# A change to a kernel

A Trainium2 kernel in Tile for eight cores. Each change is traced through the code before it is run; then its result is given, and at the end why.

## The inputs

From the reference program:

~~~python
kernel_name = 'mk_decoder_preln_d1_seqx_r4_75b89a'
~~~

The reference program's inputs, by name, type and shape, before any split over the cores:

~~~text
x: bfloat16 [4, 512, 512]
ctx_1024: bfloat16 [4, 512, 256]
L0_attn_Wq: bfloat16 [512, 2048]
L0_attn_Wk: bfloat16 [512, 128]
L0_attn_Wv: bfloat16 [512, 128]
L0_attn_Wo: bfloat16 [2048, 512]
L0_xattn_in_proj_w: bfloat16 [512, 256]
L0_xattn_conv_w: bfloat16 [512, 1, 4]
L0_xattn_conv_b: bfloat16 [512]
L0_xattn_x_proj_w: bfloat16 [48, 512]
L0_xattn_dt_proj_w: bfloat16 [512, 16]
L0_xattn_dt_proj_b: bfloat16 [512]
L0_xattn_A_log: bfloat16 [512, 16]
L0_xattn_D: bfloat16 [512]
L0_ffn_gate_w: bfloat16 [32, 512]
L0_ffn_gate_bias: bfloat16 [32]
L0_ffn_fc1_w: bfloat16 [256, 512]
L0_ffn_fc2_w: bfloat16 [512, 256]
L0_ffn_w1: bfloat16 [32, 256, 256]
L0_ffn_w2: bfloat16 [32, 256, 256]
L0_ffn_shared_up_w: bfloat16 [1024, 512]
L0_ffn_shared_down_w: bfloat16 [512, 1024]
~~~

## The kernel

This version passes the check below. Parts that the changes do not touch are left out, as marked.

~~~python
from contextlib import ExitStack
import numpy as np
import ml_dtypes
import concourse.bass as bass
from concourse import mybir
from concourse.libnrt import get_dma_mask_from_physical, logical_to_physical_core_id
F32 = mybir.dt.float32
BF = mybir.dt.bfloat16
F16 = mybir.dt.float16
I32 = mybir.dt.int32
AF = mybir.ActivationFunctionType
ALU = mybir.AluOpType
PSUM = bass.MemoryType.PSUM
POOL = mybir.EngineType.Pool
PAIR = ("core_a", "core_b")
ALL = ("core_a", "core_b", "hbm")
SCALE = float(1.0 / np.sqrt(128.0))
def input_shard_spec():
    return {
        "x": (PAIR, None, None),
        "ctx_1024": (PAIR, None, None),
        "L0_ffn_w1": (ALL, None, None),
        "L0_ffn_w2": (ALL, None, None),
        "L0_ffn_shared_up_w": (ALL, None),
        "L0_ffn_shared_down_w": (None, ALL),
    }
def _route(arm, peer):
    src = arm.logical
    dst = src - src % 8 + peer
    ps = logical_to_physical_core_id(src)
    pd = logical_to_physical_core_id(dst)
    return pd % 8, arm.pa.rid, get_dma_mask_from_physical(ps, pd)
def _consts():
    eye = np.eye(128, dtype=np.float32)
    mk = np.zeros((2, 128, 2, 128), np.float32)
    mk[0, :, 0] = eye
    mk[1, :, 1] = eye
    ic = np.zeros((128, 160), np.float32)
    ic[:, 0:128] = eye
    for n in range(32):
        ic[16 + n, 128 + n] = 1
        ic[80 + n, 128 + n] = 1
    return mk, ic
def _sz(dt):
    return 4 if dt == F32 else 2
def kernel(tc, ins, outs):
    nc = tc.nc
# ... lines 48 to 50 left out
    W = {k.split("_", 2)[2] if k.startswith("L0_") else k: v for k, v in ins.items()}
# ... lines 52 to 58 left out
    with ExitStack() as st:
        P = st.enter_context(tc.tile_pool(name="P", bufs=1))
        PS = st.enter_context(tc.tile_pool(name="PS", bufs=1, space=PSUM))
        DR = st.enter_context(tc.tile_pool(name="DR", bufs=1, space=bass.MemoryType.DRAM))
        nm = [0]
        def T(shape, dt, name, off, bufs=1):
            return P.tile(shape, dt, name=name, tag=name, bufs=bufs, offset=off)
        class Region:
            def __init__(self, base, size):
                self.p, self.end = base, base + size
            def __call__(self, shape, dt, name, bufs=1):
                n = _sz(dt) * int(np.prod(shape[1:]))
                n = (n + 31) // 32 * 32
                off = self.p
                self.p += n * bufs
                assert self.p <= self.end, (name, self.p, self.end)
                if bufs > 1:
                    return lambda: T(shape, dt, name, off, bufs)
                return T(shape, dt, name, off)
        def ps(tag, bufs, shape=(128, 512), dt=F32):
            nm[0] += 1
            return PS.tile(list(shape), dt, name=f"{tag}{nm[0]}", tag=tag, bufs=bufs)
        K = 1024
        base = [0]
        def region(size):
            size = int(size)
            r = base[0]
            base[0] += size
            return r, size
        cst = region(106.75 * K)
        rW, rA, rE, rM, rD, rX = (region(k * K) for k in (16, 16, 27, 10, 24, 8))
        C = Region(*cst)
        every = C([128, 8, 5120], BF, "every")
        gpar = C([128, 2, 2, 128], F32, "gpar")
        xdr = C([112, 512], F32, "xdr")
        gath = nc.dram_tensor("gath", [2, 8, 128, 512], BF).ap()
# ... lines 95 to 102 left out
        def cnt(src, dst):
            return bin(get_dma_mask_from_physical(
                logical_to_physical_core_id(src), logical_to_physical_core_id(dst)
            )).count("1")
        def pair_send(dst, srcs, sem, lat):
            for arm in tc.SwitchCoreId([POOL], n=128):
                r = arm.logical % 8
                tp, rid, mask = _route(arm, r ^ 1)
                cc.remote_dma(
                    dst, srcs[r % 2], remote_sem=sem, pid=tp, routing_id=rid, dma_engine_mask=mask
                )
                cc.wait_inc(sem, cnt(arm.logical ^ 1, arm.logical), acquire=[dst], expected_ns=lat)
        A = Region(rD[0] + 4 * K, 28 * K)
        D = Region(*rD)
        xnT = D([128, 4, 512], F16, "xnT")
        inw = A([128, 2, 256], BF, "inw")
        ctx_sb = A([128, 4, 256], BF, "ctx_sb")
        idc = C([128, 160], BF, "idc")
        xs = C([128, 2, 2, 512], BF, "xs")
        cw = C([128, 2, 4], BF, "cw")
        cb = C([128, 2], BF, "cb")
        xpw = A([48, 2, 128], BF, "xpw")
        dtw = C([128, 2, 112], BF, "dtw")
        dtb = C([128, 2], BF, "dtb")
        dpar = C([128, 2], BF, "dpar")
        alog = C([128, 2, 16], BF, "alog")
        wk = A([128, 4, 128], BF, "wk")
        wv = A([128, 4, 128], BF, "wv")
        nc.vector.memset(dtw[:], 0.0)
        blocks = lambda k, pat: W[k].rearrange(pat, two=2, p=128)[own]
        nc.scalar.dma_start(out=ctx_sb[:], in_=ctx[0].rearrange("(b p) m -> p b m", p=128))
        nc.scalar.dma_start(out=idc[:], in_=nc.inline_tensor(ic_np.astype(bf), name="c_id")[:, :])
        nc.sync.dma_start(out=inw[:], in_=blocks("in_proj_w", "(j two p) d -> two p j d"))
        nc.sync.dma_start(out=cw[:], in_=blocks("conv_w", "(j two p) o t -> two p j (o t)"))
        xv = x[0].rearrange("(j two p) d -> p j two d", two=2, p=128)
        for j in range(2):
            nc.scalar.dma_start(out=xs[:, j], in_=xv[:, j])
        nc.sync.dma_start(out=xpw[:], in_=blocks("x_proj_w", "r (j two p) -> two r j p"))
        nc.sync.dma_start(out=alog[:], in_=blocks("A_log", "(j two p) n -> two p j n"))
        nc.sync.dma_start(out=cb[:], in_=blocks("conv_b", "(j two p) -> two p j"))
        nc.sync.dma_start(out=dtw[:, :, 0:16], in_=blocks("dt_proj_w", "(j two p) r -> two p j r"))
        nc.sync.dma_start(out=dtb[:], in_=blocks("dt_proj_b", "(j two p) -> two p j"))
        nc.sync.dma_start(out=dpar[:], in_=blocks("D", "(j two p) -> two p j"))
        nc.sync.dma_start(out=wk[:], in_=W["Wk"].rearrange("(k p) e -> p k e", p=128))
        nc.sync.dma_start(out=wv[:], in_=W["Wv"].rearrange("(k p) e -> p k e", p=128))
        w1n = T([128, 4, 2, 256], BF, "w1n", rA[0] + 8 * K)
        w2n = T([128, 4, 2, 256], BF, "w2n", rA[0] + 12 * K)
        upn = T([128, 4, 128], BF, "upn", rA[0] + 5 * K)
        dnn = T([128, 4, 128], BF, "dnn", rA[0] + 6 * K)
        xn = T([128, 4, 512], F16, "xn", rE[0] + 18 * K)
        gb = C([128, 32], BF, "gb")
        mk = C([128, 2, 128], F32, "mk")
        WQ = W["Wq"].rearrange("(k p) e -> p k e", p=128)
        def wload(name, slot, src):
            t = T([128, 4, 512], BF, name, slot)
            nc.sync.dma_start(out=t[:], in_=src)
            return t
        WO = W["Wo"].rearrange("(k p) e -> p k e", p=128)
        nc.sync.dma_start(out=w1n[:], in_=W["w1"].rearrange("e (a p) l -> p e a l", p=128))
        nc.sync.dma_start(out=w2n[:], in_=W["w2"].rearrange("e (a p) l -> p e a l", p=128))
        nc.sync.dma_start(out=upn[:], in_=W["shared_up_w"].rearrange("p (k d) -> p k d", k=4))
        nc.sync.dma_start(out=dnn[:], in_=W["shared_down_w"].rearrange("(k p) i -> p k i", p=128))
        wqs = [wload(f"wq{k}", rW[0] + 4 * K * k, WQ[:, :, 512 * k : 512 * (k + 1)]) for k in (0, 1)]
        nc.sync.dma_start(out=gb[:], in_=W["gate_bias"][:].unsqueeze(0).to_broadcast([128, 32]))
        nc.sync.dma_start(out=mk[:], in_=nc.inline_tensor(mk_np, name="c_mk")[own])
        fc1T = C([128, 4, 256], BF, "fc1T")
        fc2T = C([128, 2, 512], BF, "fc2T")
        gwT = C([128, 4, 32], BF, "gwT")
        xdp = T([112, 512], F32, "xdp", rW[0] + 8 * K)
        st.enter_context(tc.manual_schedule(engines={
            mybir.EngineType.PE, mybir.EngineType.Activation, mybir.EngineType.DVE, POOL,
            mybir.EngineType.SP,
        }))
        V = nc.vector
        warm = T([128, 512], BF, "warm", rM[0])
        V.memset(warm[:], 0.0)
        idb = idc[:, 0:128]
        idh = C([128, 128], F16, "idh")
        idf = C([128, 128], F32, "idf")
        cbf = C([128, 2], F32, "cbf")
        cwf = C([128, 2, 4], F32, "cwf")
        mhalf = C([128, 1], F32, "mhalf")
        V.memset(mhalf[:], -0.5)
        ctxT = A([128, 2, 512], BF, "ctxT")
        inT = A([128, 2, 256], BF, "inT")
        u = C([128, 2, 512], F32, "u")
        xh = A([128, 2, 515], BF, "xh")
        xl = A([128, 2, 515], BF, "xl")
        uh = A([128, 2, 512], BF, "uh")
        ul = A([128, 2, 512], BF, "ul")
        xpT = A([128, 2, 112], BF, "xpT")
        xd32 = A([112, 512], F32, "xd32")
        diag = A([128, 8, 128], BF, "diag")
        va = C([128, 4, 129], F16, "va")
        nc.gpsimd.memset(xh[:, :, 0:3], 0.0)
        nc.gpsimd.memset(xl[:, :, 0:3], 0.0)
        nc.gpsimd.memset(xpT[:], 0.0)
        nc.gpsimd.memset(va[:, :, 128:129], 1.0)
        def pe_busy(n):
            t = ps("y", 1)
            for _ in range(n):
                nc.tensor.matmul(t[:], lhsT=warm[:, 0:128], rhs=warm[:], start=True, stop=True)
        pe_busy(8)
        t = ps("m", 3, (128, 2, 512), BF)
        for m in range(2):
            for b in range(4):
                nc.tensor.transpose(
                    t[:, m, b * 128 : (b + 1) * 128], ctx_sb[:, b, m * 128 : (m + 1) * 128], idb
                )
        nc.scalar.copy(ctxT[:, 0], t[:, 0])
        V.tensor_copy(ctxT[:, 1], t[:, 1])
        t = ps("m", 3, (128, 2, 256), BF)
        for m in range(2):
            for b in range(2):
                nc.tensor.transpose(
                    t[:, m, b * 128 : (b + 1) * 128], inw[:, b, m * 128 : (m + 1) * 128], idb
                )
        V.tensor_copy(inT[:], t[:])
        pe_busy(4)
        xin = []
        for e in range(2):
            p = ps("bc", 2)
            xin.append(p)
            for k in range(2):
                nc.tensor.matmul(
                    p[:], lhsT=inT[:, k, e * 128 : (e + 1) * 128], rhs=ctxT[:, k, :],
                    start=(k == 0), stop=(k == 1),
                )
        V.tensor_copy(cwf[:], cw[:])
        nc.scalar.copy(xh[:, 0, 3:515], xin[0][:])
        nc.scalar.copy(xh[:, 1, 3:515], xin[1][:])
        for k in range(4):
            V.tensor_scalar(diag[:, k, :], idb, cwf[:, 0, k : k + 1], None, ALU.mult)
        nc.gpsimd.tensor_tensor(
            diag[:, 4:8], idb.unsqueeze(1).to_broadcast([128, 4, 128]),
            cwf[:, 1].unsqueeze(2).to_broadcast([128, 4, 128]), ALU.mult,
        )
        nc.gpsimd.tensor_copy(idf[:], idb)
        for e in range(2):
            V.tensor_tensor(xl[:, e, 3:515], xin[e][:], xh[:, e, 3:515], ALU.subtract)
        aexp = C([128, 2, 16], F32, "aexp")
        nc.scalar.activation(aexp[:], alog[:], AF.Exp)
        V.tensor_copy(cbf[:], cb[:])
        tx = ps("m", 3, (128, 2, 64), BF)
        for e in range(2):
            nc.tensor.transpose(tx[:, e, 0:48], xpw[:, e, :], idb[0:48, 0:48])
        qs = [ps("S", 2), ps("S", 2)]
        for e in range(2):
            i = 0
            for s in (xh, xl):
                for k in range(4):
                    nc.tensor.matmul(
                        qs[e][:], lhsT=diag[:, e * 4 + k, :], rhs=s[:, e, k : k + 512],
                        start=(i == 0), stop=(i == 7),
                    )
                    i += 1
            nc.scalar.activation(u[:, e, :], qs[e][:], AF.Silu, bias=cbf[:, e : e + 1])
        V.tensor_copy(xpT[:, :, 0:48], tx[:, :, 0:48])
        V.tensor_copy(xpT[:, :, 64:112], tx[:, :, 0:48])
        V.tensor_copy(idh[:], idb)
        f_s6 = C([128, 6], F32, "s6", 4)
        f_mv = C([128, 2], F32, "mv", 4)
        f_rs = C([128, 1], F32, "rs", 4)
        def ln_stats(src):
            s6, mv, rs = f_s6(), f_mv(), f_rs()
            V.bn_stats(s6[:], src)
            V.bn_aggr(mv[:], s6[:])
            V.tensor_scalar(mv[:, 1:2], mv[:, 1:2], 1e-5, None, ALU.add)
            nc.gpsimd.tensor_tensor(rs[:], mv[:, 1:2], mhalf[:], ALU.pow)
            return mv, rs
        LX = {}
        LX[0] = ln_stats(xs[:, 0, 0, :])
        dtT = C([112, 2, 128], BF, "dtT")
        for e in range(2):
            V.tensor_copy(uh[:, e, :], u[:, e, :])
            V.tensor_tensor(ul[:, e, :], u[:, e, :], uh[:, e, :], ALU.subtract)
        p = ps("m", 3)
        for e in range(2):
            for k, s in enumerate((uh, ul)):
                nc.tensor.matmul(
                    p[0:112, :], lhsT=xpT[:, e, :], rhs=s[:, e, :],
                    start=(e == 0 and k == 0), stop=(e == 1 and k == 1),
                )
        nc.scalar.copy(xdp[:], p[0:112, :])
        for arm in tc.SwitchCoreId([POOL], n=128):
            r = arm.logical % 8
            tp, rid, mask = _route(arm, r ^ 1)
            cc.remote_dma(xdr[:], xdp[:], remote_sem=s_x, pid=tp, routing_id=rid, dma_engine_mask=mask)
        for b in (1, 2, 3):
            LX[b] = ln_stats(xs[:, b // 2, b % 2, :])
            if b == 1:
                V.tensor_copy(dtw[:, :, 64:80], dtw[:, :, 0:16])
        mine = T([128, 5120], BF, "mine", rM[0])
        def ex_t(e):
            t = ps("m", 3, (128, 1024), BF)
            if e < 4:
                for kl in range(2):
                    for a in range(2):
                        for h, w in ((0, w1n), (512, w2n)):
                            nc.tensor.transpose(
                                t[:, h + kl * 256 + a * 128 : h + kl * 256 + (a + 1) * 128],
                                w[:, e, a, kl * 128 : (kl + 1) * 128], idb,
                            )
            else:
                for k in range(4):
                    nc.tensor.transpose(t[:, k * 128 : (k + 1) * 128], upn[:, k, :], idb)
                    nc.tensor.transpose(t[:, 512 + k * 128 : 512 + (k + 1) * 128], dnn[:, k, :], idb)
            return lambda eng: eng(mine[:, e * 1024 : (e + 1) * 1024], t[:])
        for e in (0, 1):
            ex_t(e)(nc.scalar.copy)
        t = ps("m", 3, (128, 2, 128), BF)
        for j in range(2):
            nc.tensor.transpose(t[0:112, j, :], dtw[:, j, :], idb)
        for arm in tc.SwitchCoreId([POOL], n=128):
            cc.wait_inc(s_x, cnt(arm.logical ^ 1, arm.logical), acquire=[xdr[:]], expected_ns=5000)
        for b in range(4):
            mv, rs = LX[b]
            V.tensor_scalar(
                xn[:, b, :], xs[:, b // 2, b % 2, :], mv[:, 0:1], rs[:], ALU.subtract, ALU.mult
            )
        V.tensor_copy(dtT[:], t[0:112, :, :])
        aneg = C([128, 2, 16], F32, "aneg")
        V.tensor_scalar(aneg[:], aexp[:], -1.0, None, ALU.mult)
        dtbf = C([128, 2], F32, "dtbf")
        V.tensor_copy(dtbf[:], dtb[:])
        dpf = C([128, 2], F32, "dpf")
        V.tensor_copy(dpf[:], dpar[:])
        for b in range(4):
            t = ps("m", 3, (128, 4, 128), F16)
            for k in range(4):
                nc.tensor.transpose(t[:, k, :], xn[:, b, k * 128 : (k + 1) * 128], idh[:])
            (V.tensor_copy if b % 2 else nc.scalar.copy)(xnT[:, :, b * 128 : (b + 1) * 128], t[:])
        kT = C([128, 512], F16, "kT")
        p = ps("m", 3)
        for k in range(4):
            nc.tensor.matmul(p[:], lhsT=wk[:, k, :], rhs=xnT[:, k, :], start=(k == 0), stop=(k == 3))
        nc.scalar.copy(kT[:], p[:])
        xd = C([112, 512], BF, "xd")
        dt = T([128, 2, 512], F32, "dt", rX[0])
        dtu = T([128, 2, 512], F32, "dtu", rX[0] + 4 * K)
        E2 = Region(*rE)
        f_da = E2([128, 2, 256], F32, "da", 4)
        f_ss = E2([128, 2, 256], F32, "ss", 7)
        f_bs = E2([128, 1, 256], F32, "bs", 3)
        f_yt = lambda: T([128, 2, 256], F32, "yt", rE[0] + 8 * K + 14 * K + 3 * K)
        carry = C([128, 16, 2], F32, "carry")
        U = [dict() for _ in range(32)]
        y = [None, None]
        def lsl(i):
            c = i // 16
            return slice(c * 256, (c + 1) * 256)
        def sc_bc(i):
            u_ = [(0, i), (1, i - 2)]
            u_ = [(k, m) for k, m in u_ if 0 <= m < 32]
            bc = ps("bc", 2, (128, 2, 256))
            for k, m in u_:
                col = 128 + 16 * k + m % 16
                nc.tensor.matmul(
                    bc[:, k, :], lhsT=idc[0:112, col : col + 1].to_broadcast([112, 128]),
                    rhs=xd[:, lsl(m)], start=True, stop=True,
                )
            if i < 32:
                bs = f_bs()
                nc.scalar.copy(bs[:, 0, :], bc[:, 0, :])
                U[i]["bs"] = bs
            if i >= 2:
                U[i - 2]["c"] = bc
        def sc_da(i):
            da = f_da()
            U[i]["da"] = da
            for j in range(2):
                nc.scalar.activation(
                    da[:, j, :], dt[:, j, lsl(i)], AF.Exp, scale=aneg[:, j, i % 16 : i % 16 + 1]
                )
        def sc_db(i):
            ss = f_ss()
            U[i]["s"] = ss
            nc.gpsimd.tensor_tensor(
                ss[:], dtu[:, :, lsl(i)], U[i]["bs"][:].to_broadcast([128, 2, 256]), ALU.mult
            )
        f_pT = D([128, 4, 512], F16, "pT", 2)
# ... lines 384 to 392 left out
        H = [dict() for _ in range(8)]
        def at_q(hp, a):
            d = H[hp]
            wq = wqs[hp // 2]
            if a == 0:
                d["qp"] = ps("m", 3)
            p = d["qp"]
            for k in range(4):
                c = (hp % 2) * 256 + a * 128
                nc.tensor.matmul(
                    p[:, a * 256 : (a + 1) * 256], lhsT=wq[:, k, c : c + 128],
                    rhs=xqT[:, k, :, :], start=(k == 0), stop=(k == 3),
                )
            if a == 1:
                d["q"] = f_qT()
                nc.scalar.copy(d["q"][:], p[:].rearrange("p (a q) -> p a q", a=2))
        def at_s(hp, t4):
            d = H[hp]
            if t4 == 0:
                d["p"] = f_pT()
            s = ps("S", 2)
            nc.tensor.matmul(
                s[:], lhsT=kT[:, t4 * 128 : (t4 + 1) * 128], rhs=d["q"][:], start=True, stop=True
            )
            nc.scalar.activation(d["p"][:, t4, :], s[:], AF.Exp, scale=SCALE)
        def at_av(hp):
            d = H[hp]
            d["av"] = []
            for qb in range(2):
                av = ps("m", 3, (128, 2, 129))
                for a in range(2):
                    for t4 in range(4):
                        c = a * 256 + qb * 128
                        nc.tensor.matmul(
                            av[:, a, :], lhsT=d["p"][:, t4, c : c + 128], rhs=va[:, t4, :],
                            start=(t4 == 0), stop=(t4 == 3),
                        )
                d["av"].append(av)
        def at_norm(hp):
            d = H[hp]
            d["o"] = f_o16()
            for qb in range(2):
                rc = rcs[:, 4 * hp + 2 * qb : 4 * hp + 2 * qb + 2].unsqueeze(2)
                av = d["av"][qb]
                nc.vector.reciprocal(rc, av[:, :, 128:129])
                nc.vector.tensor_tensor(
                    d["o"][:, qb, :, :], av[:, :, 0:128], rc.to_broadcast([128, 2, 128]), ALU.mult
                )
        def at_t(hp):
            d = H[hp]
            t = ps("m", 3, (128, 4, 128), F16)
            for a in range(2):
                for qb in range(2):
                    nc.tensor.transpose(t[:, a * 2 + qb, :], d["o"][:, qb, a, :], idh[:])
            nc.scalar.copy(
                oTt[:, 2 * hp : 2 * hp + 2, :].rearrange("p a q -> p (a q)"),
                t[:].rearrange("p a q -> p (a q)"),
            )
        def sc_scan(i, j):
            ss, da = U[i]["s"], U[i]["da"]
            nc.vector.tensor_tensor_scan(
                ss[:, j, :], da[:, j, :], ss[:, j, :],
                0.0 if i < 16 else carry[:, i % 16, j : j + 1], ALU.mult, ALU.add,
            )
        def sc_carry(i):
            if i < 16:
                nc.gpsimd.tensor_copy(carry[:, i, :], U[i]["s"][:, :, 255])
        def sc_mul(i):
            ss = U[i]["s"]
            nc.vector.tensor_tensor(
                ss[:], ss[:], U[i]["c"][:, 1:2, :].to_broadcast([128, 2, 256]), ALU.mult
            )
        def sc_add(i):
            if i % (4 if i < 16 else 2):
                nc.gpsimd.tensor_tensor(U[i]["s"][:], U[i - 1]["s"][:], U[i]["s"][:], ALU.add)
        def sc_sum(i):
            w = 4 if i < 16 else 2
            if i % w == w - 1:
                n = i % 16
                if n == w - 1:
                    y[i // 16] = ps("y", 1, (128, 2, 256))
                nc.tensor.matmul(
                    y[i // 16][:], lhsT=idf[:], rhs=U[i]["s"][:], start=(n == w - 1), stop=(n == 15)
                )
        def step(i, extras, small=()):
            def few(k):
                for op in small[k] if small else ():
                    op()
            if i + 2 < 34:
                sc_bc(i + 2)
            if i + 2 < 32:
                sc_da(i + 2)
            if 0 <= i - 1 < 32:
                sc_carry(i - 1)
            if i + 1 < 32:
                sc_db(i + 1)
            if i < 32:
                sc_scan(i, 0)
            few(0)
            if i < 32:
                sc_scan(i, 1)
            few(1)
            if 0 <= i - 2 < 32:
                sc_add(i - 2)
            if 0 <= i - 1 < 32:
                sc_mul(i - 1)
            few(2)
            for f in extras:
                f()
            if 0 <= i - 3 < 32:
                sc_sum(i - 3)
        V.tensor_tensor(xd32[:], xdp[:], xdr[:], ALU.add)
        V.tensor_copy(xd[:], xd32[:])
        V.tensor_tensor(xd[64:112, :], xd32[64:112, :], xd[64:112, :], ALU.subtract)
        pdt = []
        for j in range(2):
            p = ps("m", 3)
            pdt.append(p)
            nc.tensor.matmul(p[:], lhsT=dtT[:, j, :], rhs=xd[:], start=True, stop=True)
        sc_bc(0)
        for j in range(2):
            nc.scalar.activation(dt[:, j, :], pdt[j][:], AF.Softplus, bias=dtbf[:, j : j + 1])
            V.tensor_tensor(dtu[:, j, :], dt[:, j, :], u[:, j, :], ALU.mult)
        sc_da(0)
        sc_bc(1)
        sc_db(0)
        sc_da(1)
        xqT = C([128, 4, 2, 128], F16, "xqT")
        for j in range(2):
            V.tensor_copy(
                xqT[:, :, j : j + 1, :],
                xnT[:].rearrange("p k (j two q) -> p k j two q", j=2, two=2)[:, :, j, ownV, :],
            )
        at_q(0, 0)
        at_q(0, 1)
        p = ps("m", 3)
        for b in range(4):
            for k in range(4):
                nc.tensor.matmul(
                    p[:, b * 128 : (b + 1) * 128], lhsT=xnT[:, k, b * 128 : (b + 1) * 128],
                    rhs=wv[:, k, :], start=(k == 0), stop=(k == 3),
                )
        V.tensor_copy(va[:, :, 0:128], p[:].rearrange("p (b e) -> p b e", b=4))
        at_q(1, 0)
        at_q(1, 1)
        for k in (2, 3):
            wqs.append(wload(f"wq{k}", rW[0] + 4 * K * k, WQ[:, :, 512 * k : 512 * (k + 1)]))
        fc1n = T([128, 2, 512], BF, "fc1n", rA[0])
        fc2n = T([128, 4, 256], BF, "fc2n", rA[0] + 2 * K)
        gwn = T([32, 512], BF, "gwn", rA[0] + 4 * K)
        nc.sync.dma_start(out=fc1n[:], in_=W["fc1_w"].rearrange("(a p) d -> p a d", p=128))
        nc.sync.dma_start(out=fc2n[:], in_=W["fc2_w"].rearrange("(a p) d -> p a d", p=128))
        nc.sync.dma_start(out=gwn[:], in_=W["gate_w"][:, :])
        wos = [None] * 4
        def wo_load(k):
            wos[k] = wload(f"wo{k}", (rW if k < 2 else rA)[0] + 4 * K * k, WO[:, 4 * k : 4 * k + 4, :])
        A2 = Region(*rA)
        x1 = A2([128, 2, 512], F32, "x1")
        z = A2([128, 2, 512], F32, "z")
        x2 = A2([128, 2, 512], F32, "x2")
        f_nb = C([128, 1], F32, "nb", 2)
        OP = [None, None]
        def oproj(qb, lo, hi):
            if lo == 0:
                OP[qb] = ps("m", 3)
            for k in range(lo, hi):
                nc.tensor.matmul(
                    OP[qb][:], lhsT=oTt[:, k, qb * 128 : (qb + 1) * 128], rhs=wos[k // 4][:, k % 4, :],
                    start=(k == 0), stop=(k == 15),
                )
        LS = [None, None]
        def x1_a(qb):
            nc.vector.tensor_tensor(
                x1[:, qb : qb + 1, :], OP[qb][:].unsqueeze(1), xs[:, qb, ownV, :], ALU.add
            )
        def at_flag():
            nc.vector.tensor_scalar(rbig[:], rcs[:], 1.0, None, ALU.is_gt)
            nc.vector.scalar_tensor_tensor(rbad[:], rcs[:], 2.0**-25, rbig[:], ALU.is_lt, ALU.max)
            p = ps("m", 3, (128, 32))
            nc.tensor.matmul(p[0:1, :], lhsT=va[:, 0, 128:129], rhs=rbad[:], start=True, stop=True)
            nc.vector.tensor_reduce(nbf[:], p[0:1, :], mybir.AxisListType.X, ALU.add)
            nc.vector.tensor_copy(nbad[:], nbf[:])
        def at_safe():
            for hp in range(8):
# ... lines 577 to 586 left out
                d["q"] = f_qT()
                nc.scalar.copy(d["q"][:], qp[:].rearrange("p (a q) -> p a q", a=2))
                d["p"] = f_pT()
                for a in range(2):
                    for qb in range(2):
                        s = ps("S", 2)
                        nc.tensor.matmul(
                            s[:], lhsT=d["q"][:, a, qb * 128 : (qb + 1) * 128], rhs=kT[:],
                            start=True, stop=True,
                        )
                        nc.vector.tensor_reduce(mx[:], s[:], mybir.AxisListType.X, ALU.max)
                        nc.vector.tensor_scalar(mx[:], mx[:], -SCALE, None, ALU.mult)
                        pe = T([128, 512], F16, f"pe{hp}{a}{qb}", rD[0] + 2 * K)
                        nc.scalar.activation(pe[:], s[:], AF.Exp, bias=mx[:], scale=SCALE)
                        t = ps("m", 3, (128, 4, 128), F16)
                        for t4 in range(4):
                            nc.tensor.transpose(t[:, t4, :], pe[:, t4 * 128 : (t4 + 1) * 128], idh[:])
                        c = a * 256 + qb * 128
                        nc.vector.tensor_copy(d["p"][:, :, c : c + 128], t[:])
# ... lines 606 to 611 left out
        def at_check():
            bad = nc.values_load(
                nbad[0:1, 0:1], engines=[mybir.EngineType.PE, mybir.EngineType.Activation, mybir.EngineType.DVE, mybir.EngineType.SP],
                min_val=0, max_val=4096,
            )
            with tc.If(bad > 0):
                at_safe()
        def x1_s(qb):
            LS[qb] = ln_stats(x1[:, qb, :])
        def x1_b(qb):
            mv, rs = LS[qb]
            nb = f_nb()
            nc.vector.tensor_scalar(nb[:], mv[:, 0:1], rs[:], -1.0, ALU.mult, ALU.mult)
            nc.scalar.activation(z[:, qb, :], x1[:, qb, :], AF.Silu, bias=nb[:], scale=rs[:])
        f_g = A2([128, 2, 2, 128], F32, "g", 2)
        YT = [None, None]
        def fin_a(c):
            L = slice(c * 256, (c + 1) * 256)
            YT[c] = yt = f_yt()
            for j in range(2):
                nc.vector.scalar_tensor_tensor(
                    yt[:, j, :], u[:, j, L], dpf[:, j : j + 1], y[c][:, j, :], ALU.mult, ALU.add
                )
        def fin_b(c):
            L = slice(c * 256, (c + 1) * 256)
            G[c] = g = f_g()
            yt = YT[c]
            for j in range(2):
                nc.vector.tensor_tensor(
                    g[:, :, j, :], yt[:, j, :].rearrange("p (r l) -> p r l", r=2),
                    z[:, j, L].rearrange("p (r l) -> p r l", r=2), ALU.mult,
                )
            pair_send(gpar[:, c], (g[:, 1], g[:, 0]), s_g[c], 4000)
# ... lines 645 to 657 left out
        GS = {k: C([128, n], F32, "g_" + k) for k, n in
# ... lines 659 to 661 left out
        N = [dict(), dict()]
        def h_x2p(j, g):
            p = N[j]["xp"] = ps("m", 3)
            for c in range(4):
                jj, hh = c // 2, c % 2
                pc = p[:, c * 128 : (c + 1) * 128]
                nc.tensor.matmul(pc, lhsT=g[:, hh, jj, :], rhs=mk[:, hh, :], start=True, stop=False)
                nc.tensor.matmul(pc, lhsT=gpar[:, j, jj, :], rhs=mk[:, 1 - hh, :], start=False, stop=True)
        def h_x2v(j):
            nc.vector.tensor_tensor(x2[:, j, :], x1[:, j, :], N[j]["xp"][:], ALU.add)
            N[j]["ln"] = ln_stats(x2[:, j, :])
        def h_nf(j):
            mv, rs = N[j]["ln"]
            nf, nh = f_nf, f_nh
            nc.vector.tensor_scalar(nf[:], x2[:, j, :], mv[:, 0:1], rs[:], ALU.subtract, ALU.mult)
            nc.scalar.copy(nh[:], nf[:])
        def h_nl(j):
            nc.vector.tensor_tensor(f_nl[:], f_nf[:], f_nh[:], ALU.subtract)
        def h_t(j, which):
            s = (f_nh, f_nl)[which]
            d = (f_nxT, f_nlT)[which]()
            N[j]["nx" if which == 0 else "nl"] = d
            t = ps("m", 3, (128, 4, 128), BF)
            for k in range(4):
                nc.tensor.transpose(t[:, k, :], s[:, k * 128 : (k + 1) * 128], idb)
            nc.scalar.copy(d[:], t[:])
        def h_gate(j):
            lg = ps("m", 3, (128, 32))
            i = 0
            for s in (N[j]["nx"], N[j]["nl"]):
                for k in range(4):
                    nc.tensor.matmul(
                        lg[:], lhsT=s[:, k, :], rhs=gwT[:, k, :], start=(i == 0), stop=(i == 7)
                    )
                    i += 1
            ex = N[j]["ex"] = GS["ex"]
            nc.scalar.activation(ex[:], lg[:], AF.Exp, scale=-1.0)
        def h_route(j):
            ex = GS["ex"]
            sc, sb, m8, gs, g8, pen, t8, wsl_, sm = (GS[k] for k in
                ("sc", "sb", "m8", "gs", "g8", "pen", "t8", "ws", "sum"))
            cwb = N[j]["cwb"] = f_cwb()
            m83 = m8[:].rearrange("p (a b) -> p a b", a=4)
            sb3 = sb[:].rearrange("p (a b) -> p a b", a=4)
            V = nc.vector
            ops = [
                lambda: V.tensor_scalar(ex[:], ex[:], 1.0, None, ALU.add),
                lambda: V.reciprocal(sc[:], ex[:]),
                lambda: V.tensor_tensor(sb[:], sc[:], gb[:], ALU.add),
            ] + [
                lambda q=q: V.max(out=m8[:, 8 * q : 8 * q + 8], in_=sb[:, 8 * q : 8 * q + 8]) for q in range(4)
            ] + [
                lambda: V.memset(gs[:, 4:8], -1e30),
                lambda: V.tensor_tensor(gs[:, 0:4], m83[:, :, 0], m83[:, :, 1], ALU.add),
                lambda: V.max(out=g8[:], in_=gs[:]),
                lambda: V.tensor_scalar(pen[:], gs[:, 0:4], g8[:, 1:2], -1e30, ALU.is_lt, ALU.mult),
                lambda: V.tensor_tensor(sb3, sb3, pen[:].unsqueeze(2).to_broadcast([128, 4, 8]), ALU.add),
                lambda: V.max(out=t8[:], in_=sb[:]),
                lambda: V.scalar_tensor_tensor(wsl_[:], sb[:], t8[:, 7:8], sc[:], ALU.is_ge, ALU.mult),
                lambda: V.tensor_reduce(sm[:], wsl_[:], mybir.AxisListType.X, ALU.add),
                lambda: V.reciprocal(sm[:], sm[:]),
                lambda: V.tensor_scalar(cwb[:], wsl_[:], sm[:], 2.5, ALU.mult, ALU.mult),
            ]
            return ops
        def h_cw(j):
            cwb = N[j]["cwb"]
            t = ps("m", 3, (128, 128), BF)
            nc.tensor.transpose(t[0:32, :], cwb[:], idb)
            cwT = N[j]["cwT"] = f_cwT()
            nc.vector.tensor_copy(cwT[:], t[0:32, :])
            N[j]["cw"] = T([128, 32, 1, 128], BF, f"cwbc{j}", rE[0] if j else rM[0])
        def h_cwb(j, g):
            p = ps("bc", 2, (128, 4, 128)) if j else ps("m", 3, (128, 4, 128))
            for q in range(4):
                nc.tensor.matmul(
                    p[:, q, :], lhsT=idb[0:32, 4 * g + q : 4 * g + q + 1].to_broadcast([32, 128]),
                    rhs=N[j]["cwT"][:], start=True, stop=True,
                )
            nc.scalar.copy(N[j]["cw"][:, 4 * g : 4 * g + 4, 0, :], p[:])
        def l_lat(j):
            xlT = N[j]["xl"] = f_xl()
            nxT = N[j]["nx"]
            p = ps("m", 3, (128, 2, 128))
            for a in range(2):
                for k in range(4):
                    nc.tensor.matmul(
                        p[:, a, :], lhsT=fc1T[:, k, a * 128 : (a + 1) * 128], rhs=nxT[:, k, :],
                        start=(k == 0), stop=(k == 3),
                    )
            nc.scalar.copy(xlT[:], p[:])
        def l_up(j, i):
            nxT = N[j]["nx"]
            if i == 0:
                N[j]["hs"] = f_hs()
            p = ps("S", 2, (128, 4, 128))
            for a in range(4):
                for k in range(4):
                    nc.tensor.matmul(
                        p[:, a, :], lhsT=every[:, i + a, 4096 + k * 128 : 4096 + (k + 1) * 128],
                        rhs=nxT[:, k, :], start=(k == 0), stop=(k == 3),
                    )
            nc.scalar.activation(N[j]["hs"][:, i : i + 4, :], p[:], AF.Relu)
        def l_sq(j, i):
            r3 = N[j]["hs"][:, i : i + 4, :]
            nc.vector.tensor_tensor(r3, r3, r3, ALU.mult)
        def l_down(j):
            acc = N[j]["acc"] = ps("m", 3)
            for i in range(8):
                nc.tensor.matmul(
                    acc[:], lhsT=N[j]["hs"][:, i, :], rhs=every[:, i, 4608:5120], start=(i == 0), stop=False
                )
        def e_up(j, ep, sq):
            p = ps("S", 2, (128, 2, 2, 128))
            w = every[:, ep // 2]
            xlT = N[j]["xl"]
            for e2 in range(2):
                o = ((2 * ep + e2) % 4) * 1024
                for a in range(2):
                    for k in range(2):
                        nc.tensor.matmul(
                            p[:, e2, a, :], lhsT=w[:, o + k * 256 + a * 128 : o + k * 256 + (a + 1) * 128],
                            rhs=xlT[:, k, :], start=(k == 0), stop=(k == 1),
                        )
            rl = N[j][ep] = f_rl()
            nc.scalar.activation(rl[:], p[:], AF.Relu)
            if sq is not None:
                nc.scalar.activation(rl[:], rl[:], AF.Square)
        def e_mul(j, ep, sq):
            rl = N[j][ep]
            c = N[j]["cw"][:, 2 * ep : 2 * ep + 2].to_broadcast([128, 2, 2, 128])
            if sq is None:
                rw = f_rw()
                nc.vector.tensor_tensor(rw[:], rl[:], c, ALU.mult)
                nc.vector.tensor_tensor(rl[:], rw[:], rl[:], ALU.mult)
            else:
                nc.vector.tensor_tensor(rl[:], rl[:], c, ALU.mult)
        def e_down(j, ep):
            w = every[:, ep // 2]
            hT = N[j][ep]
# ... lines 801 to 803 left out
            for e2 in range(2):
                o = ((2 * ep + e2) % 4) * 1024 + 512
                for b in range(2):
                    for a in range(2):
                        nc.tensor.matmul(
                            yl[:, b, :], lhsT=w[:, o + a * 256 + b * 128 : o + a * 256 + (b + 1) * 128],
                            rhs=hT[:, e2, a, :], start=(ep == 0 and e2 == 0 and a == 0 and b == 0),
                            stop=(ep == 15 and e2 == 1 and a == 1), skip_group_check=True,
                        )
        ov = out.rearrange("b (j two p) d -> j b two p d", two=2, p=128)
        def tail(j):
            acc, yl = N[j]["acc"], N[j]["yl"]
            ylT, ob = f_yl(), f_ob()
            nc.scalar.copy(ylT[:], yl[:])
            for b in range(2):
                nc.tensor.matmul(
                    acc[:], lhsT=ylT[:, b, :], rhs=fc2T[:, b, :], start=False, stop=(b == 1)
                )
            nc.vector.tensor_tensor(ob[:], acc[:], x2[:, j, :], ALU.add)
            for arm in tc.SwitchCoreId([POOL, mybir.EngineType.SP], n=128):
                r = arm.logical % 8
                if r == 0:
                    cc.wait_inc(s_o[j], sum(cnt(arm.logical + q, arm.logical) for q in range(1, 8)), acquire=[gath])
                    nc.sync.dma_start(out=ov[j, 0, 0], in_=ob[:])
                    for q in range(1, 8):
                        nc.sync.dma_start(out=ov[j, q // 2, q % 2], in_=gath[j, q])
                else:
                    tp, rid, mask = _route(arm, 0)
                    cc.remote_dma(
                        gath[j, r], ob[:], remote_sem=s_o[j], pid=tp, routing_id=rid, dma_engine_mask=mask
                    )
        def fc_t(which):
            if which == 0:
                t = ps("m", 3, (128, 4, 256), BF)
                for k in range(4):
                    for a in range(2):
                        nc.tensor.transpose(
                            t[:, k, a * 128 : (a + 1) * 128], fc1n[:, a, k * 128 : (k + 1) * 128], idb
                        )
                nc.vector.tensor_copy(fc1T[:], t[:])
            elif which == 1:
                t = ps("m", 3, (128, 2, 512), BF)
                for k in range(2):
                    for a in range(4):
                        nc.tensor.transpose(
                            t[:, k, a * 128 : (a + 1) * 128], fc2n[:, a, k * 128 : (k + 1) * 128], idb
                        )
                nc.vector.tensor_copy(fc2T[:], t[:])
            else:
                t = ps("m", 3, (128, 4, 32), BF)
                for k in range(4):
                    nc.tensor.transpose(t[:, k, :], gwn[:, k * 128 : (k + 1) * 128], idb[0:32, 0:32])
                nc.scalar.copy(gwT[:], t[:])
        inc = []
        def gather_weights():
            inc.append(cc.remote_dma_broadcast_einops(
                every[:], mine[:], remote_sem=s_w, repeat="R p f -> S p R f"
            ))
        G = [None, None]
        X = {i: [] for i in range(40)}
        FN = {i: [[], [], []] for i in range(40)}
        def fine(i, k, f, *a):
            FN[i][k].append(lambda: f(*a))
        def add(i, f, *a):
            X[i].append(lambda: f(*a))
        for i in range(14):
            hp = 1 + i // 2
            if i % 2 == 0:
                add(i, at_s, hp, 0)
                add(i, at_s, hp, 1)
                if hp >= 2:
                    add(i, at_t, hp - 2)
                if hp < 7:
                    if hp == 1:
                        add(i, at_q, hp + 1, 0)
                    add(i, at_q, hp + 1, 1)
            else:
                add(i, at_s, hp, 2)
                add(i, at_s, hp, 3)
                add(i, at_av, hp - 1)
                if hp < 6:
# ... lines 885 to 904 left out
        EX = {}
        for k in range(3):
            add(9 + 2 * k, fc_t, k)
            e = 2 + k
            add(1 + 2 * k, lambda e=e: EX.update({e: ex_t(e)}))
            fine(2 + 2 * k, 2, lambda e=e: EX[e](nc.vector.tensor_copy))
        add(7, gather_weights)
        add(2, wo_load, 0)
        for k in (1, 2, 3):
            add(7, wo_load, k)
        F = b + 7
        add(F, fin_b, 0)
        add(F + 2, lambda: h_x2p(0, G[0]))
        fine(F + 3, 0, h_x2v, 0)
        fine(F + 4, 0, h_nf, 0)
        fine(F + 4, 2, h_nl, 0)
        add(F + 4, h_t, 0, 0)
        add(F + 4, h_t, 0, 1)
        add(F + 5, lambda: cc.wait_inc(s_w, inc[0], acquire=[every[:]]))
        add(F + 5, h_gate, 0)
        add(F + 5, l_lat, 0)
        for k, op in enumerate(h_route(0)):
            fine(F + 6 + k // 9, k % 9 // 3, op)
        add(F + 6, l_up, 0, 0)
        add(F + 7, h_cw, 0)
        add(F + 7, l_up, 0, 4)
        fine(F + 8, 2, l_sq, 0, 0)
        fine(F + 8, 2, l_sq, 0, 4)
        add(F + 8, h_cwb, 0, 0)
        add(F + 8, h_cwb, 0, 1)
        add(F + 9, l_down, 0)
        ne = [0]
        LA = 3
        def moe(j, sq=None):
            ep = ne[0]
            if ep < 16:
                e_up(j, ep, sq)
            if j == 0 and ep % 2 == 0 and 4 <= ep < 16:
                h_cwb(j, ep // 2)
            if 1 <= ep <= 16:
                e_mul(j, ep - 1, sq)
            if LA <= ep < 16 + LA:
                e_down(j, ep - LA)
            ne[0] += 1
        for i in range(F + 8, 35):
            add(i, moe, 0, 1)
        for t4 in range(4):
            at_s(0, t4)
        for i in range(35):
            step(i, X[i], FN[i])
        fin_a(1)
        fin_b(1)
        RT = h_route(1)
        stages = [
            lambda: h_x2p(1, G[1]), lambda: h_x2v(1), lambda: h_nf(1), lambda: (h_nl(1), h_t(1, 0)),
            lambda: (h_t(1, 1), l_lat(1)), lambda: (h_gate(1), l_up(1, 0)),
            lambda: [op() for op in RT[0:6]], lambda: ([op() for op in RT[6:12]], l_up(1, 4)),
            lambda: [op() for op in RT[12:]], lambda: h_cw(1),
        ]
        for q in range(24):
            if ne[0] < 16 + LA:
                moe(0, 1)
                if ne[0] == 16 + LA:
                    tail(0)
            if q >= 4 and q - 4 < len(stages):
                stages[q - 4]()
        for g in range(8):
            h_cwb(1, g)
        l_sq(1, 0)
        l_sq(1, 4)
        l_down(1)
        ne[0] = 0
        for ep in range(16 + LA):
            moe(1)
        tail(1)
~~~

## The check

Each version is built for the chip and then run in the instruction-level simulator with its race detector on. The run must end, and the outputs must be finite and agree with the reference within bounds. A version can fail by a data race, a semaphore race, a deadlock, NaN or inf, wrong values, a read of memory that it has not written, or a refusal by the build. The simulator fills memory that was never written with NaN and refuses most reads of bytes that still belong to an earlier tile. Tile gives a tile its slot at its first write; tiles of one tag take their slots in the order in which the code first writes them, while other ready work may be reordered; a deadlock over slots is found when the kernel is built.

## Change 1, to the kernel above

~~~diff
--- before.py
+++ after.py
@@ -174,7 +174,7 @@
             mybir.EngineType.SP,
         }))
         V = nc.vector
-        warm = T([128, 512], BF, "warm", rM[0])
+        warm = T([128, 512], BF, "warm", rE[0] + 25 * K)
         V.memset(warm[:], 0.0)
         idb = idc[:, 0:128]
         idh = C([128, 128], F16, "idh")
@@ -183,7 +183,7 @@
         cwf = C([128, 2, 4], F32, "cwf")
         mhalf = C([128, 1], F32, "mhalf")
         V.memset(mhalf[:], -0.5)
-        ctxT = A([128, 2, 512], BF, "ctxT")
+        ctxT = [A([128, 512], BF, f"ctxT{m}") for m in range(2)]
         inT = A([128, 2, 256], BF, "inT")
         u = C([128, 2, 512], F32, "u")
         xh = A([128, 2, 515], BF, "xh")
@@ -203,14 +203,13 @@
             for _ in range(n):
                 nc.tensor.matmul(t[:], lhsT=warm[:, 0:128], rhs=warm[:], start=True, stop=True)
         pe_busy(8)
-        t = ps("m", 3, (128, 2, 512), BF)
         for m in range(2):
+            t = ps("m", 3, (128, 512), BF)
             for b in range(4):
                 nc.tensor.transpose(
-                    t[:, m, b * 128 : (b + 1) * 128], ctx_sb[:, b, m * 128 : (m + 1) * 128], idb
-                )
-        nc.scalar.copy(ctxT[:, 0], t[:, 0])
-        V.tensor_copy(ctxT[:, 1], t[:, 1])
+                    t[:, b * 128 : (b + 1) * 128], ctx_sb[:, b, m * 128 : (m + 1) * 128], idb
+                )
+            (V.tensor_copy if m else nc.scalar.copy)(ctxT[m][:], t[:])
         t = ps("m", 3, (128, 2, 256), BF)
         for m in range(2):
             for b in range(2):
@@ -225,9 +224,10 @@
             xin.append(p)
             for k in range(2):
                 nc.tensor.matmul(
-                    p[:], lhsT=inT[:, k, e * 128 : (e + 1) * 128], rhs=ctxT[:, k, :],
+                    p[:], lhsT=inT[:, k, e * 128 : (e + 1) * 128], rhs=ctxT[k][:],
                     start=(k == 0), stop=(k == 1),
                 )
+        pe_busy(2)
         V.tensor_copy(cwf[:], cw[:])
         nc.scalar.copy(xh[:, 0, 3:515], xin[0][:])
         nc.scalar.copy(xh[:, 1, 3:515], xin[1][:])
@@ -270,12 +270,15 @@
             V.tensor_scalar(mv[:, 1:2], mv[:, 1:2], 1e-5, None, ALU.add)
             nc.gpsimd.tensor_tensor(rs[:], mv[:, 1:2], mhalf[:], ALU.pow)
             return mv, rs
-        LX = {}
-        LX[0] = ln_stats(xs[:, 0, 0, :])
+        LX = [(f_s6(), f_mv(), f_rs()) for _ in range(4)]
+        for b in range(2):
+            V.bn_stats(LX[b][0][:], xs[:, 0, b, :])
         dtT = C([112, 2, 128], BF, "dtT")
         for e in range(2):
             V.tensor_copy(uh[:, e, :], u[:, e, :])
             V.tensor_tensor(ul[:, e, :], u[:, e, :], uh[:, e, :], ALU.subtract)
+            if e == 0:
+                V.bn_stats(LX[2][0][:], xs[:, 1, 0, :])
         p = ps("m", 3)
         for e in range(2):
             for k, s in enumerate((uh, ul)):
@@ -288,10 +291,13 @@
             r = arm.logical % 8
             tp, rid, mask = _route(arm, r ^ 1)
             cc.remote_dma(xdr[:], xdp[:], remote_sem=s_x, pid=tp, routing_id=rid, dma_engine_mask=mask)
-        for b in (1, 2, 3):
-            LX[b] = ln_stats(xs[:, b // 2, b % 2, :])
-            if b == 1:
-                V.tensor_copy(dtw[:, :, 64:80], dtw[:, :, 0:16])
+        V.bn_stats(LX[3][0][:], xs[:, 1, 1, :])
+        V.tensor_copy(dtw[:, :, 64:80], dtw[:, :, 0:16])
+        for s6, mv, rs in LX:
+            V.bn_aggr(mv[:], s6[:])
+        for s6, mv, rs in LX:
+            V.tensor_scalar(mv[:, 1:2], mv[:, 1:2], 1e-5, None, ALU.add)
+            nc.gpsimd.tensor_tensor(rs[:], mv[:, 1:2], mhalf[:], ALU.pow)
         mine = T([128, 5120], BF, "mine", rM[0])
         def ex_t(e):
             t = ps("m", 3, (128, 1024), BF)
@@ -313,10 +319,11 @@
         t = ps("m", 3, (128, 2, 128), BF)
         for j in range(2):
             nc.tensor.transpose(t[0:112, j, :], dtw[:, j, :], idb)
+        pe_busy(9)
         for arm in tc.SwitchCoreId([POOL], n=128):
             cc.wait_inc(s_x, cnt(arm.logical ^ 1, arm.logical), acquire=[xdr[:]], expected_ns=5000)
         for b in range(4):
-            mv, rs = LX[b]
+            _, mv, rs = LX[b]
             V.tensor_scalar(
                 xn[:, b, :], xs[:, b // 2, b % 2, :], mv[:, 0:1], rs[:], ALU.subtract, ALU.mult
             )
@@ -333,10 +340,10 @@
                 nc.tensor.transpose(t[:, k, :], xn[:, b, k * 128 : (k + 1) * 128], idh[:])
             (V.tensor_copy if b % 2 else nc.scalar.copy)(xnT[:, :, b * 128 : (b + 1) * 128], t[:])
         kT = C([128, 512], F16, "kT")
-        p = ps("m", 3)
+        pk = ps("m", 3)
         for k in range(4):
-            nc.tensor.matmul(p[:], lhsT=wk[:, k, :], rhs=xnT[:, k, :], start=(k == 0), stop=(k == 3))
-        nc.scalar.copy(kT[:], p[:])
+            nc.tensor.matmul(pk[:], lhsT=wk[:, k, :], rhs=xnT[:, k, :], start=(k == 0), stop=(k == 3))
+        pe_busy(6)
         xd = C([112, 512], BF, "xd")
         dt = T([128, 2, 512], F32, "dt", rX[0])
         dtu = T([128, 2, 512], F32, "dtu", rX[0] + 4 * K)
@@ -509,20 +516,22 @@
             p = ps("m", 3)
             pdt.append(p)
             nc.tensor.matmul(p[:], lhsT=dtT[:, j, :], rhs=xd[:], start=True, stop=True)
-        sc_bc(0)
-        for j in range(2):
-            nc.scalar.activation(dt[:, j, :], pdt[j][:], AF.Softplus, bias=dtbf[:, j : j + 1])
-            V.tensor_tensor(dtu[:, j, :], dt[:, j, :], u[:, j, :], ALU.mult)
-        sc_da(0)
-        sc_bc(1)
-        sc_db(0)
-        sc_da(1)
         xqT = C([128, 4, 2, 128], F16, "xqT")
         for j in range(2):
             V.tensor_copy(
                 xqT[:, :, j : j + 1, :],
                 xnT[:].rearrange("p k (j two q) -> p k j two q", j=2, two=2)[:, :, j, ownV, :],
             )
+        V.tensor_copy(kT[:], pk[:])
+        nc.scalar.activation(dt[:, 0, :], pdt[0][:], AF.Softplus, bias=dtbf[:, 0:1])
+        V.tensor_tensor(dtu[:, 0, :], dt[:, 0, :], u[:, 0, :], ALU.mult)
+        sc_bc(0)
+        nc.scalar.activation(dt[:, 1, :], pdt[1][:], AF.Softplus, bias=dtbf[:, 1:2])
+        V.tensor_tensor(dtu[:, 1, :], dt[:, 1, :], u[:, 1, :], ALU.mult)
+        sc_da(0)
+        sc_bc(1)
+        sc_db(0)
+        sc_da(1)
         at_q(0, 0)
         at_q(0, 1)
         p = ps("m", 3)
@@ -532,7 +541,7 @@
                     p[:, b * 128 : (b + 1) * 128], lhsT=xnT[:, k, b * 128 : (b + 1) * 128],
                     rhs=wv[:, k, :], start=(k == 0), stop=(k == 3),
                 )
-        V.tensor_copy(va[:, :, 0:128], p[:].rearrange("p (b e) -> p b e", b=4))
+        nc.scalar.copy(va[:, :, 0:128], p[:].rearrange("p (b e) -> p b e", b=4))
         at_q(1, 0)
         at_q(1, 1)
         for k in (2, 3):
@@ -939,8 +948,8 @@
             ep = ne[0]
             if ep < 16:
                 e_up(j, ep, sq)
-            if j == 0 and ep % 2 == 0 and 4 <= ep < 16:
-                h_cwb(j, ep // 2)
+            if ep % 2 == 0 and ep < 12:
+                h_cwb(j, ep // 2 + 2)
             if 1 <= ep <= 16:
                 e_mul(j, ep - 1, sq)
             if LA <= ep < 16 + LA:
@@ -948,30 +957,49 @@
             ne[0] += 1
         for i in range(F + 8, 35):
             add(i, moe, 0, 1)
-        for t4 in range(4):
-            at_s(0, t4)
+        at_s(0, 0)
+        at_s(0, 1)
+        for f in (lambda: at_s(0, 3), lambda: at_s(0, 2)):
+            X[0].insert(0, f)
         for i in range(35):
             step(i, X[i], FN[i])
         fin_a(1)
         fin_b(1)
+        def M(n=1):
+            for _ in range(n):
+                if ne[0] < 16 + LA:
+                    moe(0, 1)
+                    if ne[0] == 16 + LA:
+                        tail(0)
+        def R(lo, hi):
+            for op in RT[lo:hi]:
+                op()
+        M(5)
+        h_x2p(1, G[1])
+        h_x2v(1)
+        h_nf(1)
+        h_nl(1)
+        M(3)
+        h_t(1, 0)
+        h_t(1, 1)
+        M()
         RT = h_route(1)
-        stages = [
-            lambda: h_x2p(1, G[1]), lambda: h_x2v(1), lambda: h_nf(1), lambda: (h_nl(1), h_t(1, 0)),
-            lambda: (h_t(1, 1), l_lat(1)), lambda: (h_gate(1), l_up(1, 0)),
-            lambda: [op() for op in RT[0:6]], lambda: ([op() for op in RT[6:12]], l_up(1, 4)),
-            lambda: [op() for op in RT[12:]], lambda: h_cw(1),
-        ]
-        for q in range(24):
-            if ne[0] < 16 + LA:
-                moe(0, 1)
-                if ne[0] == 16 + LA:
-                    tail(0)
-            if q >= 4 and q - 4 < len(stages):
-                stages[q - 4]()
-        for g in range(8):
-            h_cwb(1, g)
+        h_gate(1)
+        l_lat(1)
+        l_up(1, 0)
+        R(0, 6)
+        M()
+        R(6, 12)
+        l_up(1, 4)
+        M()
+        R(12, 18)
+        M()
+        h_cw(1)
+        h_cwb(1, 0)
+        h_cwb(1, 1)
         l_sq(1, 0)
         l_sq(1, 4)
+        M(20)
         l_down(1)
         ne[0] = 0
         for ep in range(16 + LA):
~~~

### Trace

1. Hunks in order.
- `warm` moves from `rM[0]` to `rE[0] + 25 * K` (1 KiB per partition).
- `ctxT` becomes two `[128, 512]` tiles, each filled from its own "m" tile; the `xin` right operand follows, and `pe_busy(2)` is added on tag "y".
- `LX` becomes four tuples. `bn_stats`, `bn_aggr`, add and `pow` are grouped, and the `dtw` copy moves.
- `pe_busy(9)` and `pe_busy(6)` are added. `p` for kT becomes `pk`, drained later by Vector.
- xqT copies and kT go before Softplus; `sc_bc(0)` goes between the two Softplus calls.
- The `va` copy goes to Scalar.
- `h_cwb` in `moe` runs at even ep below 12, for both j.
- `at_s(0,2)` and `at_s(0,3)` move into `X[0]`.
- The tail loop is unrolled through `M` and `R`.

2. Does warm overlap something live? In rE (27 K), da holds 4×2 K = 0–8 K, ss 7×2 K = 8–22 K, bs 3×1 K = 22–25 K, and xn 18–22 K. `f_yt` sits at 8+14+3 = 25 K with 2 K, so warm (25–26 K) shares bytes with yt only. The last reader of warm is `pe_busy(6)`, written before the step loop. yt is first written by `fin_a`, later in the text, so its first write waits for an earlier release. The move also removes a conflict: `mine` at `rM[0]` is written by `ex_t(0)` before `pe_busy(9)` reads warm.

3. Region A: the old ctxT was 2×512×2 = 2048 bytes; the two new tiles are 1024 each, so offsets after them are unchanged. For m=0, four transposes fill `t` (1 KiB, one bank) and Scalar copies it into `ctxT[0]`; for m=1 Vector writes `ctxT[1]`. The matmul reads `ctxT[k][:]` for k=0,1, both written. Tag "m" has 3 slots; t0, t1 and the inT tile fill them, and `tx` waits on drains written earlier.

4. Tag "y", 1 buffer: each `pe_busy` takes a fresh tile that nothing reads. The first real user is `sc_sum(3)`, when n = 3. All writers before it are on TensorE. It opens with `start=(n == w - 1)`, which per the Trainium skill's PSUM page clears the bank's written bits and overwrites. No warm value leaks.

5. LX: are slots taken in the right order? s6 first writes are LX[0], LX[1], LX[2] (inside the e==0 trip), LX[3]; mv goes 0–3 in the aggr loop and rs 0–3 in the last loop. Four buffers, four tiles. Sources `xs[:,0,0]`, `[0,1]`, `[1,0]`, `[1,1]` match `b // 2, b % 2`. The `pow` ops precede the `s_x` wait on the Pool queue, so Vector's xn never needs that wait. The `dtw[:, :, 64:80]` copy still precedes the dtw transposes. Same-engine read-after-write on Vector needs a semaphore by the skill's VectorE page; Tile places it from tile accesses, so grouping changes nothing there.

6. Can pk deadlock "m"? The order of first writes is the four xnT tiles, pk, pdt0, pdt1, qp0. pk, pdt0 and pdt1 occupy all three slots; qp0 needs one of them released. Vector's order is xd32, xd, xd subtraction, xqT twice, `V.tensor_copy(kT[:], pk[:])`, then dtu. Its kT copy depends only on earlier matmuls. Scalar's order is Softplus 0, bs 0, Softplus 1, da 0, bs 1, da 1, q0, va, q1. TensorE's is pdt0, pdt1, bc0, bc1, q0, va, q1. No operation waits on one behind it. kT is written before the first `at_s`.

7. Legality: Scalar reading fp32 PSUM into F16 `va` and Vector reading `pk` into F16 `kT` have one PSUM input each and SBUF outputs. The ones column 128 of va is written by Pool and disjoint.

8. `at_s`: two inserts at 0, with 3 first and 2 second, give `X[0] = [at_s(0,2), at_s(0,3), at_s(1,0), ...]`. `d["p"]` is created in `at_s(0,0)`. The query of head pair 0 is read before `at_q(2, 1)` in the same step draws another query tile, and `at_av(0)` comes in step 1. All four slices of p are written by then.

9. h_cwb indices: ep 0, 2, …, 10 give g = 2, 3, …, 7. Groups 0 and 1 come earlier for both j (at F+8, and before `M(20)`). `e_mul` of pair 4 reads entries 8–9, group 2, issued at ep 0; pairs 14 and 15 read group 7, issued at ep 10 while their `e_mul` runs at ep 15 and 16. Every entry is written before its read.

10. Tail counts: M totals 5+3+1+1+1+1+20 = 32, above the 19 trips needed, and M stops at 19, so `tail(0)` is called once and precedes `l_down(1)`. RT has 3+4+10 = 17 operations; slices 0–6, 6–12 and 12–18 cover them all. RT is bound before R is called, and `h_gate(1)` writes `ex` before R(0, 6).

11. Does `h_cw(1)` overwrite cwT while j=0 needs it? Twelve moe trips precede it, so ep ≥ 11 was reached at least and group 7 (ep 10) was already issued. The same holds if some trips ran in steps.

12. `l_lat(1)` comes after nine trips of M, as in the old loop (q = 8), so an xl buffer shared by both halves meets the same readers. hs of j=0 was read by `l_down(0)` at F+9.

13. "m" slots in the tail: acc and possibly yl of j=0 hold up to two; the allocation of yl is partly left out in `e_down`. One slot remains for h_cwb, xp, t, lg and lat tiles. Each is drained by an operation written right after it, before the next request: xp by `h_x2v`, t by Scalar, the `h_cw` tile by Vector.

14. `cw` of j=1 (8 K at `rE[0]`) is now first written before `tail(0)`. It covers the da slots, last read by scan 31. Some j=0 tile offsets are left out, but the printed rE users there are finished, and j=0 expert work starts while da is still live.

15. Every suspicion closes on printed lines. The riskiest new access is the early cw write of j=1 beside unfinished j=0 work, closed by step 9's indices and the finished da readers. The likely result is a clean run with matching values; the residual risk is an unseen tile offset.

Verdict before the run: it passes the check (chance of passing: 86 in 100).

### Result

The version passed the check.

## Why change 1 passed

A near version deadlocked:

~~~text
concourse.bass_interp.DeadlockException: Deadlock detected!
Tile mine_438 (needed by I-448, InstTensorCopy from kernel.py::316) is waiting for a slot of tag 'mine' (without tag= or offset=, a tile's tag is its name) of pool 'P' (bufs=1); live tiles on the bytes of that tag's free slots: warm_164.
Tile wq2_731 (needed by I-732, InstDMACopy from kernel.py::158) is waiting for a slot of tag 'wq2' (without tag= or offset=, a tile's tag is its name) of pool 'P' (bufs=1); live tiles on the bytes of that tag's free slots: xdp_161.
[cut]
~~~

From that version to this one:

~~~diff
--- before.py
+++ after.py
@@ -175,5 +175,5 @@
         }))
         V = nc.vector
-        warm = T([128, 512], BF, "warm", rM[0])
+        warm = T([128, 512], BF, "warm", rE[0] + 25 * K)
         V.memset(warm[:], 0.0)
         idb = idc[:, 0:128]
~~~

The easiest place to break was the placement of `warm`. The change adds `pe_busy(9)` and `pe_busy(6)`, which read `warm` after the text has already started to fill `mine`. The passing version puts `warm` at `rE[0] + 25 * K`, clear of `mine`. Among the printed tiles, only `yt` later uses those bytes, and `fin_a` writes it long after `pe_busy(6)`.

The near version kept `warm` at `rM[0]`, the base of `mine`. Its message says `mine_438` waits for its slot while `warm_164` is live on those bytes. The deciding rule comes from that message and the check's slot rule: a tile gets its bytes at its first write, once the earlier tile there is released.

The first `nc.scalar.copy` into `mine` therefore waits for `pe_busy(6)`. On TensorE that stands behind the `pk` matmuls, which need all of `xnT`. Half of `xnT` is copied by Scalar, behind the stuck `mine` copy, so the cycle closes. The message's second line, `wq2_731` behind `xdp_161`, is likely a consequence: the later work that would release `xdp` is never reached.

In the kernel before the change, `rM[0]` was safe because the last reader, `pe_busy(4)`, came before `mine`. The deadlock is found while building, so nothing reaches a chip.

The trace in hindsight. The forecast was right. Step 2 decided it: it places `warm` away from `mine`, names `pe_busy(6)` as the last reader, and says the move removes the conflict with `pe_busy(9)`. It does not follow that conflict to the cycle.

Step 5 is false in "precede the `s_x` wait on the Pool queue": `cc.wait_inc` by default executes nothing and holds no engine; later accesses to `xdr` wait.

Step 14's "now first written before `tail(0)`" is a guess: the number of `moe` trips inside the steps depends on `F`, set from a left-out `b`. Step 13 rests on the left-out `yl` allocation. The pass settles step 13's doubt, since a deadlock over slots is found when the kernel is built; for step 14 it shows only that the simulator found no fault.

To carry over. When a change adds readers of a scratch tile placed by fixed offset, find its new last reader and check whether another tile on those bytes is first written earlier, on work that the reader's engine must wait for.
